# A change to a kernel

A Trainium2 kernel in Tile for eight cores. Each change is traced through the code before it is run; then its result is given, and at the end why.

## The inputs

From the reference program:

~~~python
kernel_name = 'mk_seq_preln_d1_jaxref_r8_27410b'
~~~

The reference program's inputs, by name, type and shape, before any split over the cores:

~~~text
L0_attn_hidden_states: bfloat16 [4, 512, 256]
L0_attn_norm1_w: bfloat16 [256]
L0_attn_in_proj_w: bfloat16 [256, 1288]
L0_attn_conv_w: bfloat16 [768, 4]
L0_attn_conv_b: bfloat16 [768]
L0_attn_dt_bias: bfloat16 [8]
L0_attn_A_log: bfloat16 [8]
L0_attn_D_param: bfloat16 [8]
L0_attn_mixer_norm_w: bfloat16 [512]
L0_attn_out_proj_w: bfloat16 [512, 256]
L0_attn_norm2_w: bfloat16 [256]
L0_attn_gate_w: bfloat16 [256, 704]
L0_attn_up_w: bfloat16 [256, 704]
L0_attn_down_w: bfloat16 [704, 256]
L0_ffn_gate_w: bfloat16 [256, 8]
L0_ffn_w1: bfloat16 [8, 256, 896]
L0_ffn_w2: bfloat16 [8, 896, 256]
L0_ffn_w3: bfloat16 [8, 256, 896]
~~~

## The kernel

This version passes the check below. Lines that stand in the diff are not repeated here, as marked.

~~~python
import concourse.bass as bass
import concourse.tile as tile
from concourse import mybir
from concourse.replica_groups import get_cc_xor_peer_info
F32 = mybir.dt.float32
BF = mybir.dt.bfloat16
I32 = mybir.dt.int32
ALU = mybir.AluOpType
ACT = mybir.ActivationFunctionType
AX = mybir.AxisListType
ENG = mybir.EngineType
NE = 8
CAP = 96
N_ARMS = 256
def input_shard_spec():
    return {"L0_attn_hidden_states": (("core_a", "core_b"), None, None)}
def kernel(tc, ins, outs):
# ... lines 18 to 24 stand in the diff
        tc.sbuf_pool(name="r", bufs=3) as rp,
        tc.psum_pool(name="ps", bufs=7) as pp,
        tc.psum_pool(name="pacc", bufs=1) as pa,
    ):
        def W(shape, dt, name):
            return wp.tile(shape, dt, name=name)
        def A(shape, dt, name, tag=None):
            return ap_.tile(shape, dt, name=name, tag=tag or name)
        def PS(shape=(128, 512), dt=F32):
            return pp.tile(list(shape), dt, name="ps", tag="ps")
        def rsqrt(dst, src, eps, name):
            n = dst.shape[1]
            x = A([128, n], F32, name + "_x")
            y = A([128, n], I32, name + "_y")
            t = A([128, n], F32, name + "_t")
            yf = y[:].bitcast(F32)
            def half(o):
                return [lambda: nc.vector.tensor_tensor(t[:], yf, yf, ALU.mult),
                        lambda: nc.vector.scalar_tensor_tensor(t[:], t[:], -0.5, x[:], ALU.mult, ALU.mult),
                        lambda: nc.vector.scalar_tensor_tensor(o, t[:], 1.5, yf, ALU.add, ALU.mult)]
            return [lambda: nc.vector.tensor_scalar(x[:], src, float(eps), None, ALU.add),
                    lambda: nc.vector.tensor_scalar(y[:], x[:].bitcast(I32), -0.5, float(0x5F3759DF), ALU.mult, ALU.add),
                    *half(yf), *half(dst)]
# ... lines 48 to 53 stand in the diff
        inw_src = g["in_proj_w"].rearrange("(k p) n -> p k n", p=128)
        Q.dma_start(out=inw[:, :, 512:1288], in_=inw_src[:, :, 512:1288])
        convw = W([128, 6, 4], BF, "convw")
# ... lines 57 to 62 stand in the diff
            eng.dma_start(out=t[:], in_=src[:].unsqueeze(0).to_broadcast((128, n)))
            return t
        def mask(name, dt, op, cm, step, base, n=128):
            t = W([128, n], dt, name)
            P.memset(t[:], 1.0)
            P.affine_select(out=t[:], in_=t[:], compare_op=op, fill=0.0, base=base,
                            pattern=[[step, n]], channel_multiplier=cm)
            return t
# ... lines 71 to 124 stand in the diff
        Q.dma_start(out=wg[:, :, 0:704], in_=g["gate_w"].rearrange("(k p) n -> p k n", p=128))
        Q.dma_start(out=wu[:, :, 0:704], in_=g["up_w"].rearrange("(k p) n -> p k n", p=128))
        Q.dma_start(out=wd[:, 0:5, :], in_=g["down_w"][0:640].rearrange("(k p) n -> p k n", p=128))
        Q.dma_start(out=wd[0:64, 5, :], in_=g["down_w"][640:704])
        fgw = W([128, 2, 8], BF, "fgw")
        Q.dma_start(out=fgw[:], in_=g["f_gate_w"].rearrange("(k p) n -> p k n", p=128))
        w1, w3, w2 = [], [], []
        for e in range(NE):
            w1.append(W([128, 2, 896], BF, f"w1_{e}"))
            w3.append(W([128, 2, 896], BF, f"w3_{e}"))
            w2.append(W([128, 7, 256], BF, f"w2_{e}"))
        def load_expert(e):
            Q.dma_start(out=w1[e][:], in_=g["f_w1"][e].rearrange("(k p) n -> p k n", p=128))
            Q.dma_start(out=w3[e][:], in_=g["f_w3"][e].rearrange("(k p) n -> p k n", p=128))
            Q.dma_start(out=w2[e][:], in_=g["f_w2"][e].rearrange("(k p) n -> p k n", p=128))
        load_expert(0)
        s_send = A([128, 512], BF, "s_send")
# ... lines 142 to 149 stand in the diff
        acc = pa.tile([128, 2, 256], F32, name="acc")
        def warm(n, cols=256):
            for _ in range(n):
                T.matmul(acc[:].rearrange("p a b -> p (a b)")[:, 0:cols], zero[:, 0:128], zero[:, 0:cols], start=True, stop=True)
        def own(c):
            return xb[:, bass.ds(hb * 2 + c, 1), :].rearrange("p a d -> p (a d)")
        with (
            tc.collective(replica_groups=[list(range(8))], shared_outs=[s_recv[:], gath[:]], sems=2) as cc,
        ):
            st = A([128, 3, 6], F32, "st")
            mv = A([128, 3, 2], F32, "mv")
            for c in range(2):
                V.bn_stats(st[:, c, :], own(c))
            for c in range(2):
                V.bn_aggr(mv[:, c, :], st[:, c, :])
            V.bn_stats(st[:, 2, :], xb[:, 1, :])
            V.bn_aggr(mv[:, 2, :], st[:, 2, :])
            sc = A([128, 3], F32, "sc")
            r1 = A([128, 2], F32, "r1")
# ... lines 169 to 187 stand in the diff
            for i, c in ((1, 0), (2, 1), (0, 2)):
                for k in range(2):
                    T.transpose(hTp[:, k, 128 * i:128 * i + 128], h[:, c, 128 * k:128 * k + 128], ident[:])
            hT = A([128, 2, 260], BF, "hT")
# ... lines 192 to 197 stand in the diff
                for k in range(2):
                    T.matmul(dtp[:, c, :], hT[:, k, 4 + 128 * c:132 + 128 * c], inw[:, k, 1280:1288],
                             start=(k == 0), stop=(k == 1))
            def bcc(t, n=2):
                return t[:].unsqueeze(1).to_broadcast((128, n, 8))
            v = A([128, 2, 8], F32, "v")
            ex = A([128, 2, 8], F32, "ex")
            wv = A([128, 2, 8], F32, "wv")
            ln = A([128, 2, 8], F32, "ln")
            tt = A([128, 2, 8], F32, "tt")
            dt = A([128, 2, 8], F32, "dt")
            dA = A([128, 2, 8], F32, "dA")
            dAb = A([128, 2, 8], BF, "dAb")
            xbc = A([128, 6, 260], BF, "xbc", "b3b")
            def proj(t, eng):
                p = PS([128, 260])
                for k in range(2):
                    T.matmul(p[:], inw[:, k, 512 + 128 * t:640 + 128 * t], hT[:, k, :], start=(k == 0), stop=(k == 1))
                (V.tensor_copy if eng is V else S.copy)(xbc[:, t, :], p[:])
            V.tensor_tensor(v[:], dtp[:], bcc(dtb), ALU.add)
            mkdiag(1)
# ... lines 219 to 261 stand in the diff
                        T.matmul(p[:, 128 * t:128 * t + 128], xbc[:, t, 128 * c + 1 + j:128 * c + 129 + j],
# ... lines 263 to 274 stand in the diff
            V.tensor_tensor(dte[:, 1, :], dte[:, 0, :], e23[:, 1, 1, :], ALU.mult)
            def hbc(s):
# ... lines 277 to 293 stand in the diff
            gm = A([128, 2, 128], BF, "gm")
            V.tensor_tensor(gm[:], gp[:], tri_le[:].unsqueeze(1).to_broadcast((128, 2, 128)), ALU.mult)
            for arm in tc.SwitchCoreId([ENG.Pool], n=N_ARMS):
                peer = get_cc_xor_peer_info(arm.logical, 1, node_id_4=arm.node_id_4)
                cc.remote_dma(s_recv[:], s_send[:], remote_sem=cc.sems[0], pid=peer.peer_pid,
                              routing_id=peer.peer_routing_id, dma_engine_mask=peer.peer_dma_mask)
                cc.wait_inc(cc.sems[0], peer.peer_dma_mask.bit_count(), acquire=[s_recv[:]])
            P.tensor_tensor(xdec[:, 0], xs[:, 0], hbc(dte[:, 0, :]), ALU.mult)
            dummy = A([128, 16], BF, "dummy")
            Q.dma_start(out=dummy[:], in_=s_recv[:, 0:16])
            for e in range(1, NE):
                load_expert(e)
            sz = A([128, 4, 256], BF, "sz")
            for tp in range(2):
                p = PS([128, 2, 256])
                for i in range(2):
                    t = 2 * tp + i
                    for k in range(2):
                        T.matmul(p[:, i, :], inw[:, k, 128 * t:128 * t + 128], hT[:, k, 4:260],
# ... lines 313 to 318 stand in the diff
                c, lo = q // 2, 4 * (q % 2)
                p = PS([128, 4, 128])
                T.matmul(p[:], lhs[:], ta[:, c, :, lo:lo + 4].rearrange("p t h -> p h t"), start=True, stop=True)
# ... lines 322 to 370 stand in the diff
            h1 = A([128, 2, 256], F32, "h1")
            rr = A([128, 2], F32, "rr")
            ss2 = A([128, 2], F32, "ss2")
            rs1 = A([128, 2], F32, "rs1")
            junk = A([128, 2, 256], BF, "junk")
# ... lines 376 to 386 stand in the diff
                for t in range(4):
                    T.matmul(ops[c][:], gT[:, t, cs(c)], wout[:, t, :], start=(t == 0), stop=(t == 3))
            for c in range(2):
                for t in range(4):
                    T.matmul(ssp[:, c:c + 1], sq[:, t, cs(c)], ones[:, 0:1], start=(t == 0), stop=(t == 3))
            warm(3)
            S.activation(rr[:], ssp[:], ACT.Ln, bias=epsn[:, 0:1])
            S.activation(rr[:], rr[:], ACT.Exp, scale=-0.5)
            for c in range(2):
                V.scalar_tensor_tensor(h1[:, c, :], ops[c][:], rr[:, c:c + 1], res[:, c, :], ALU.mult, ALU.add)
                S.activation(junk[:, c, :], h1[:, c, :], ACT.Square, accum_out=ss2[:, c:c + 1])
            S.activation(rs1[:], ss2[:], ACT.Ln, bias=epsn[:, 1:2])
            S.activation(rs1[:], rs1[:], ACT.Exp, scale=-0.5)
            warm(10)
            S.preload_act_table_set("silu_and_others")
            gwf = W([128, 2, 8], F32, "gwf")
            gms = W([128, 8], F32, "gms")
            V.tensor_copy(gwf[:], fgw[:])
            h2p = PS([128, 2, 256], BF)
            for c in range(2):
                V.tensor_scalar(h2[:, c, :], h1[:, c, :], rs1[:, c:c + 1], None, ALU.mult)
                P.tensor_tensor(xhr[:, c, :], h1[:, c, :], xown[:, c, :], ALU.add)
                for k in range(2):
                    T.transpose(h2p[:, k, cs(c)], h2[:, c, 128 * k:128 * k + 128], ident[:])
            h2T = A([128, 2, 256], BF, "h2T")
            V.tensor_scalar(h2T[:, 0, :], h2p[:, 0, :], n2w32[:, 0:1], None, ALU.mult)
            V.tensor_scalar(h2T[:, 1, :], h2p[:, 1, :], n2w32[:, 1:2], None, ALU.mult)
            gmp = PS([128, 8])
            for k in range(2):
                T.matmul(gmp[:], ones32[:], gwf[:, k, :], start=(k == 0), stop=(k == 1))
            V.tensor_scalar(gms[:], gmp[:], 1.0 / 256, None, ALU.mult)
            V.tensor_tensor(gwf[:], gwf[:], gms[:].unsqueeze(1).to_broadcast((128, 2, 8)), ALU.subtract)
            aT = A([128, 6, 256], BF, "aT", "b3c")
            for q in range(3):
                pg = PS([128, 2, 256])
                pu = PS([128, 2, 256])
                for p, w in ((pg, wg), (pu, wu)):
                    for i in range(2):
                        t = 2 * q + i
                        for k in range(2):
                            T.matmul(p[:, i, :], w[:, k, 128 * t:128 * t + 128], h2T[:, k, :], start=(k == 0), stop=(k == 1))
                sg = rp.tile([128, 2, 256], BF, name="sg")
                S.activation(sg[:], pg[:], ACT.Silu)
                V.tensor_tensor(aT[:, 2 * q:2 * q + 2, :], pu[:], sg[:], ALU.mult)
            x2 = A([128, 2, 256], F32, "x2")
            x2p = PS([128, 2, 256])
            x2T = A([128, 2, 256], F32, "x2T")
            for c in range(2):
                p = PS([128, 256])
                for t in range(6):
                    T.matmul(p[:], aT[:, t, cs(c)], wd[:, t, :], start=(t == 0), stop=(t == 5))
                V.tensor_tensor(x2[:, c, :], p[:], xhr[:, c, :], ALU.add)
            st2 = A([128, 2, 6], F32, "st2")
            mv2 = A([128, 2, 2], F32, "mv2")
# ... lines 441 to 451 stand in the diff
                    T.matmul(lgp[:, c, :], x2T[:, k, cs(c)], gwf[:, k, :], start=(k == 0), stop=(k == 1))
            for c in range(2):
                V.bn_aggr(mv2[:, c, :], st2[:, c, :])
            newton = rsqrt(rs2[:], mv2[:, :, 1], 1e-5, "rs2")
            for _ in range(4):
                newton.pop(0)()
            m8 = A([128, 2, 8], F32, "m8")
            msk = A([128, 2, 8], BF, "msk")
            for c in range(2):
                V.max(m8[:, c, :], lgp[:, c, :])
            newton.pop(0)()
            for c in range(2):
                V.tensor_scalar(msk[:, c, :], lgp[:, c, :], m8[:, c, 1:2], None, ALU.is_ge)
            newton.pop(0)()
            newton.pop(0)()
            newton.pop(0)()
            posp = PS([128, 3, 8])
            warm(3)
            T.matmul(posp[:, 0, :], tri_le[:], msk[:, 0, :], start=True, stop=True)
            T.matmul(posp[:, 1, :], tri_le[:], msk[:, 1, :], start=True, stop=False)
            T.matmul(posp[:, 1, :], ones[:], msk[:, 0, :], start=False, stop=True)
            T.matmul(posp[:, 2, :], ones[:], msk[:, 0, :], start=True, stop=False)
            T.matmul(posp[:, 2, :], ones[:], msk[:, 1, :], start=False, stop=True)
            pos = A([128, 2, 8], F32, "pos")
            V.tensor_tensor(pos[:], posp[:, 0:2, :], msk[:], ALU.mult)
            nmr = A([128, 1], F32, "nmr")
            V.scalar_tensor_tensor(nmr[:], mv2[:, 1, 0:1], -1.0, rs2[:, 1:2], ALU.mult, ALU.mult)
            S.activation(xn2[:, 1, :], x2[:, 1, :], ACT.Identity, scale=rs2[:, 1:2], bias=nmr[:])
            V.tensor_scalar(xn2[:, 0, :], x2[:, 0, :], mv2[:, 0, 0:1], rs2[:, 0:1], ALU.subtract, ALU.mult)
            warm(4)
            G = A([128, 2, NE, CAP], BF, "G", "b3a")
            xg = A([128, 2, NE, CAP], BF, "xg", "b3b")
            GT = A([128, NE, 2, 128], BF, "GT", "b4b")
            gs = A([128, NE], F32, "gs")
            def onehot(e):
                for c in range(2):
                    V.tensor_scalar(G[:, c, e, :], iota1[:], pos[:, c, e:e + 1], None, ALU.is_equal)
            def gather(e):
                p = PS([128, 2, CAP])
                for k in range(2):
                    for c in range(2):
                        T.matmul(p[:, k, :], xn2[:, c, 128 * k:128 * k + 128], G[:, c, e, :], start=(c == 0), stop=(c == 1))
                S.copy(xg[:, :, e, :], p[:])
            def flip(e):
                p = PS([128, 2, 128], BF)
                for c in range(2):
                    T.transpose(p[0:CAP, c, :], G[:, c, e, :], ident[:])
                S.copy(GT[0:CAP, e], p[0:CAP])
            he = [None] * NE
            ys = [None] * NE
            def up(e):
                he[e] = rp.tile([128, 7, CAP], BF, name="he")
                for lo, hi in ((0, 4), (4, 7)):
                    n = hi - lo
                    p1 = PS([128, n, CAP])
                    p3 = PS([128, n, CAP])
                    for p, w in ((p1, w1[e]), (p3, w3[e])):
                        for t in range(lo, hi):
                            for k in range(2):
                                T.matmul(p[:, t - lo, :], w[:, k, 128 * t:128 * t + 128], xg[:, k, e, :],
                                         start=(k == 0), stop=(k == 1))
                    s1 = rp.tile([128, 4, CAP], BF, name="s1")
                    S.activation(s1[:, 0:n, :], p1[:], ACT.Silu)
                    V.tensor_tensor(he[e][:, lo:hi, :], p3[:], s1[:, 0:n, :], ALU.mult)
            def down(e):
                p = PS([128, 256])
                for t in range(7):
                    T.matmul(p[0:CAP, :], he[e][:, t, :], w2[e][:, t, :], start=(t == 0), stop=(t == 6))
                ys[e] = rp.tile([128, 256], BF, name="y")
                V.tensor_scalar(ys[e][0:CAP, :], p[0:CAP, :], gs[0:CAP, e:e + 1], None, ALU.mult)
            def combine(e):
                for c in range(2):
                    T.matmul(acc[:, c, :], GT[0:CAP, e, c, :], ys[e][0:CAP, :],
                             start=(e == 0 and c == 0), stop=(e == NE - 1), skip_group_check=True)
            msum = A([128, 2], F32, "msum")
            gate = A([128, 2, 8], F32, "gate")
            gateb = A([128, 2, 8], BF, "gateb")
            hr = A([128, 2], F32, "hr")
            mx = A([128, 1], F32, "mx")
            mxi = A([128, 1], I32, "mxi")
            onehot(0)
            gather(0)
            onehot(1)
            gather(1)
            onehot(2)
            V.tensor_tensor(msum[:], m8[:, :, 0], m8[:, :, 1], ALU.add)
            V.tensor_scalar(hr[:], rs2[:], 0.5, None, ALU.mult)
            for c in range(2):
                V.tensor_scalar(gate[:, c, :], lgp[:, c, :], 2.0, msum[:, c:c + 1], ALU.mult, ALU.subtract)
            up(0)
            gather(2)
            flip(0)
            V.reduce_max(mx[:], posp[:, 2, :], AX.X)
# ... lines 545 to 568 stand in the diff
            for c in range(2):
                V.tensor_tensor(osb[:, c, :], acc[:, c, :], x2[:, c, :], ALU.add)
            for arm in tc.SwitchCoreId([ENG.Pool], n=N_ARMS):
                rank = arm.logical % 8
                base = arm.logical - rank
                if rank:
                    peer = get_cc_xor_peer_info(arm.logical, rank, node_id_4=arm.node_id_4)
                    cc.remote_dma(gath[:, rank, :], osb[:].rearrange("p a b -> p (a b)"), remote_sem=cc.sems[1],
                                  pid=peer.peer_pid, routing_id=peer.peer_routing_id, dma_engine_mask=peer.peer_dma_mask)
                else:
                    total = sum(get_cc_xor_peer_info(base + r, r, node_id_4=arm.node_id_4).peer_dma_mask.bit_count()
                                for r in range(1, 8))
                    P.tensor_copy(gath[:, 0, :], osb[:].rearrange("p a b -> p (a b)"))
                    cc.wait_inc(cc.sems[1], total, acquire=[gath[:]])
        of = out[:, :, :].flatten_outer_dims().rearrange("(r c p) d -> p r c d", c=2, p=128)
        gv = gath[:].rearrange("p r (c d) -> p r c d", c=2)
        Q.dma_start(out=of[:, 0:4], in_=gv[:, 0:4])
        S.dma_start(out=of[:, 4:8], in_=gv[:, 4:8])
        ctx_m.__exit__(None, None, None)
~~~

## The check

Each version is built for the chip and then run in the instruction-level simulator with its race detector on. The run must end, and the outputs must be finite and agree with the reference within bounds. A version can fail by a data race, a semaphore race, a deadlock, NaN or inf, wrong values, a read of memory that it has not written, or a refusal by the build. The simulator fills memory that was never written with NaN and refuses most reads of bytes that still belong to an earlier tile. Tile gives a tile its slot at its first write; tiles of one tag take their slots in the order in which the code first writes them, while other ready work may be reordered; a deadlock over slots is found when the kernel is built. The race detector takes semaphore waits and drains, with what follows from them, as order. Queue order serves between TensorE's matmuls and transposes, except in the row-tile case below; on another engine it does not order a compute instruction's write after an earlier compute instruction's read, whatever the distance. It also counts as data races, when nothing orders them, two engines on one PSUM bank and 32-partition quadrant, reads included; two matmuls from different row tiles of one tiling mode into one bank and quadrant; and two Pool instructions in which different Q7 cores both read or both write the same 16 partitions, the cores being counted from each operand's start partition. A wait on an engine's compute instruction covers its earlier compute instructions. Most reads of SBUF or PSUM bytes last written under another tensor's name are refused, padding included.

## Change 1, to the kernel above

~~~diff
--- before.py
+++ after.py
@@ -18,7 +18,6 @@
     nc = tc.nc
     out = outs[0]
     g = {k.replace("L0_attn_", "").replace("L0_ffn_", "f_"): v for k, v in ins.items()}
-    hb = nc.vector.snap(nc.vector.partition_id() % 2)
     with (
         tc.sbuf_pool(name="w", bufs=1) as wp,
         tc.sbuf_pool(name="a", bufs=1) as ap_,
@@ -48,6 +47,7 @@
         V, S, T, P, Q = nc.vector, nc.scalar, nc.tensor, nc.gpsimd, nc.sync
         ctx_m = tc.manual_schedule(engines={ENG.PE, ENG.Activation, ENG.DVE, ENG.Pool, ENG.SP})
         ctx_m.__enter__()
+        hb = V.snap(V.partition_id() % 2)
         xb = W([128, 4, 256], BF, "xb")
         Q.dma_start(out=xb[:], in_=g["hidden_states"][0].rearrange("(j p) d -> p j d", p=128))
         inw = W([128, 2, 1288], BF, "inw")
@@ -57,6 +57,8 @@
         S.dma_start(out=convw[:], in_=g["conv_w"].rearrange("(t p) j -> p t j", p=128))
         n1w = W([128, 2], BF, "n1w")
         S.dma_start(out=n1w[:], in_=g["norm1_w"].rearrange("(k p) -> p k", p=128))
+        mnw = W([128, 4], BF, "mnw")
+        n2w = W([128, 2], BF, "n2w")
         S.preload_act_table_set("natural_log_exp_and_others")
         def bc_row(eng, name, src, n):
             t = W([128, n], BF, name)
@@ -71,54 +73,44 @@
         zero = W([128, 512], BF, "zero")
         V.memset(zero[:], 0.0)
         eps_sc = W([128, 2], F32, "eps")
-        P.memset(eps_sc[:, 0:1], 1e-11 / (1.0 + 1e-6))
-        P.memset(eps_sc[:, 1:2], 1e-5)
         epsn = W([128, 2], F32, "epsn")
-        P.memset(epsn[:, 0:1], 512e-6)
-        P.memset(epsn[:, 1:2], 256e-6)
-        flag = W([128, 2], F32, "flag")
-        P.memset(flag[:, 0:1], 0.0)
-        P.memset(flag[:, 1:2], 1.0)
+        flag = W([128, 2, 2], F32, "flag")
         ident = mask("ident", BF, ALU.is_equal, 1, -1, 0)
+        for t, i, val in ((eps_sc, 0, 1e-11 / (1.0 + 1e-6)), (eps_sc, 1, 1e-5), (epsn, 0, 512e-6), (epsn, 1, 256e-6)):
+            P.memset(t[:, i:i + 1], val)
+        for i in range(2):
+            for j in range(2):
+                P.memset(flag[:, i, j:j + 1], float(i == j))
         tri_le = mask("tri_le", BF, ALU.is_ge, -1, 1, 0)
         dtb = bc_row(P, "dtb", g["dt_bias"], 8)
         alog = bc_row(P, "alog", g["A_log"], 8)
         trix = W([128, 128, 8], BF, "trix")
+        sflag = A([128, 2], F32, "sflag")
+        V.tensor_copy(sflag[:], flag[:, bass.ds(1 - hb, 1), :].rearrange("p a b -> p (a b)"))
         V.tensor_copy(trix[:], tri_le[:].unsqueeze(2).to_broadcast((128, 128, 8)))
-        convw32 = W([128, 6, 4], F32, "convw32")
-        V.tensor_copy(convw32[:], convw[:])
-        diag = W([128, 6, 4, 128], BF, "diag")
-        def mkd(eng, t, j):
-            eng.tensor_scalar(diag[:, t, j, :], ident[:], convw32[:, t, j:j + 1], None, ALU.mult)
-        for t in (0, 1):
-            for j in range(4):
-                mkd(P, t, j)
-        cbT = W([128, 2], BF, "cbT")
-        P.dma_start(out=cbT[:], in_=g["conv_b"][512:768].rearrange("(k p) -> p k", p=128))
         tri_gt32 = mask("tri_gt32", F32, ALU.is_gt, 1, -1, 0)
         ones32 = W([128, 128], F32, "ones32")
         P.memset(ones32[:], 1.0)
+        row0 = mask("row0", BF, ALU.is_equal, 1, 0, 0)
+        cbrow = W([128, 512], BF, "cbrow")
+        P.memset(cbrow[:].bitcast(F32), 0.0)
+        P.dma_start(out=cbrow[0:1, :], in_=g["conv_b"][0:512].unsqueeze(0))
+        convw32 = W([128, 6, 4], F32, "convw32")
+        diag = W([128, 6, 4, 128], BF, "diag")
+        def mkd(eng, t, j):
+            if eng is S:
+                S.mul(diag[:, t, j, :], ident[:], convw32[:, t, j:j + 1])
+            else:
+                eng.tensor_scalar(diag[:, t, j, :], ident[:], convw32[:, t, j:j + 1], None, ALU.mult)
+        cbT = W([128, 2], BF, "cbT")
+        P.dma_start(out=cbT[:], in_=g["conv_b"][512:768].rearrange("(k p) -> p k", p=128))
+        dbc = bc_row(P, "dbc", g["D_param"], 8)
         tri_gt = mask("tri_gt", BF, ALU.is_gt, 1, -1, 0)
         ones = W([128, 128], BF, "ones")
         P.memset(ones[:], 1.0)
-        row0 = mask("row0", BF, ALU.is_equal, 1, 0, 0)
-        cbrow = W([128, 512], BF, "cbrow")
-        V.memset(cbrow[:], 0.0)
-        P.dma_start(out=cbrow[0:1, :], in_=g["conv_b"][0:512].unsqueeze(0))
-        dbc = bc_row(P, "dbc", g["D_param"], 8)
-        mnw = W([128, 4], BF, "mnw")
-        P.dma_start(out=mnw[:], in_=g["mixer_norm_w"].rearrange("(k p) -> p k", p=128))
-        n2w = W([128, 2], BF, "n2w")
-        P.dma_start(out=n2w[:], in_=g["norm2_w"].rearrange("(k p) -> p k", p=128))
         wg = W([128, 2, 768], BF, "wg")
         wu = W([128, 2, 768], BF, "wu")
         wd = W([128, 6, 256], BF, "wd")
-        P.memset(wg[:, :, 704:768], 0.0)
-        P.memset(wu[:, :, 704:768], 0.0)
-        P.memset(wd[64:128, 5, :], 0.0)
-        ident32 = mask("ident32", F32, ALU.is_equal, 1, -1, 0)
-        iota1 = W([128, CAP], BF, "iota1")
-        P.iota(iota1[:], pattern=[[1, CAP]], base=1, channel_multiplier=0, allow_small_or_imprecise_dtypes=True)
         Q.dma_start(out=inw[:, :, 0:512], in_=inw_src[:, :, 0:512])
         wout0 = W([128, 4, 256], BF, "wout0")
         Q.dma_start(out=wout0[:], in_=g["out_proj_w"].rearrange("(k p) n -> p k n", p=128))
@@ -142,8 +134,18 @@
         s_recv = A([128, 512], BF, "s_recv")
         osb = A([128, 2, 256], BF, "osb")
         gath = A([128, 8, 512], BF, "gath")
+        for j in range(4):
+            mkd(P, 1, j)
         P.memset(gath[:].rearrange("p a b -> p (a b)").bitcast(F32), 0.0)
-        diags = [(t, j) for t in (4, 5, 2, 3) for j in range(4)]
+        P.dma_start(out=mnw[:], in_=g["mixer_norm_w"].rearrange("(k p) -> p k", p=128))
+        P.dma_start(out=n2w[:], in_=g["norm2_w"].rearrange("(k p) -> p k", p=128))
+        P.memset(wg[:, :, 704:768], 0.0)
+        P.memset(wu[:, :, 704:768], 0.0)
+        P.memset(wd[64:128, 5, :], 0.0)
+        ident32 = mask("ident32", F32, ALU.is_equal, 1, -1, 0)
+        iota1 = W([128, CAP], BF, "iota1")
+        P.iota(iota1[:], pattern=[[1, CAP]], base=1, channel_multiplier=0, allow_small_or_imprecise_dtypes=True)
+        diags = [(t, j) for t in (0, 4, 2, 3) for j in range(4)]
         def mkdiag(n):
             for _ in range(min(n, len(diags))):
                 mkd(V, *diags.pop(0))
@@ -169,19 +171,18 @@
             var = mv[:, :, 1]
             S.activation(sc[:], var, ACT.Ln, bias=eps_sc[:, 0:1])
             S.activation(sc[:], sc[:], ACT.Exp, scale=-0.5)
-            S.activation(r1[:], mv[:, 0:2, 1], ACT.Ln, bias=eps_sc[:, 1:2])
-            S.activation(r1[:], r1[:], ACT.Exp, scale=-0.5)
+            for j in range(2):
+                mkd(S, 5, j)
             negA = A([128, 8], F32, "negA")
             S.activation(negA[:], alog[:], ACT.Exp)
             n1w32 = W([128, 2], F32, "n1w32")
             V.tensor_scalar(n1w32[:], n1w[:], (1.0 + 1e-6) ** -0.5, None, ALU.mult)
-            sflag = A([128, 1], F32, "sflag")
-            V.tensor_copy(sflag[:], flag[:, bass.ds(1 - hb, 1)])
+            V.tensor_copy(convw32[:], convw[:])
             mkdiag(2)
             h = A([128, 3, 256], BF, "h")
             for c in range(2):
                 V.tensor_scalar(h[:, c, :], own(c), mv[:, c, 0:1], sc[:, c:c + 1], ALU.subtract, ALU.mult)
-            V.tensor_scalar(sc[:, 2:3], sc[:, 2:3], flag[:, bass.ds(hb, 1)], None, ALU.mult)
+            V.tensor_tensor(sc[:, 2:3], sc[:, 2:3], sflag[:, 0:1], ALU.mult)
             V.tensor_scalar(h[:, 2, :], xb[:, 1, :], mv[:, 2, 0:1], sc[:, 2:3], ALU.subtract, ALU.mult)
             hTp = PS([128, 2, 384], BF)
             warm(12, 512)
@@ -192,6 +193,9 @@
             mkdiag(4)
             V.tensor_scalar(hT[:, 0, :], hTp[:, 0, 124:384], n1w32[:, 0:1], None, ALU.mult)
             S.mul(hT[:, 1, :], hTp[:, 1, 124:384], n1w32[:, 1:2])
+            for j in range(2, 4):
+                mkd(S, 5, j)
+            S.activation(r1[:], mv[:, 0:2, 1], ACT.Ln, bias=eps_sc[:, 1:2])
             warm(3)
             dtp = PS([128, 2, 8])
             for c in range(2):
@@ -219,43 +223,45 @@
             V.scalar_tensor_tensor(tt[:], v[:], -1.0, v[:], ALU.mult, ALU.min)
             S.activation(ex[:], tt[:], ACT.Exp)
             mkdiag(2)
-            proj(4, V)
+            proj(0, V)
             V.tensor_scalar(wv[:], ex[:], 1.0, None, ALU.add)
             S.activation(ln[:], wv[:], ACT.Ln)
             mkdiag(1)
             V.scalar_tensor_tensor(tt[:], wv[:], 1.0, ex[:], ALU.subtract, ALU.subtract)
             mkdiag(1)
             V.scalar_tensor_tensor(tt[:], v[:], 0.0, tt[:], ALU.max, ALU.subtract)
-            proj(5, S)
+            proj(1, S)
             mkdiag(1)
             V.tensor_tensor(dt[:], ln[:], tt[:], ALU.add)
             mkdiag(1)
             V.scalar_tensor_tensor(dA[:], dt[:], -1.0, bcc(negA), ALU.mult, ALU.mult)
             V.tensor_copy(dAb[:], dA[:])
-            proj(0, V)
+            proj(4, V)
             e23p = PS([128, 2, 16])
             T.matmul(e23p[:, 0, :], tri_gt32[:], dA[:].rearrange("p a b -> p (a b)"), start=True, stop=True)
             T.matmul(e23p[:, 1, :], ones32[:], dA[:].rearrange("p a b -> p (a b)"), start=True, stop=True)
             e23 = A([128, 2, 2, 8], F32, "e23")
             S.activation(e23[:].rearrange("p a b c -> p a (b c)"), e23p[:], ACT.Exp)
-            proj(1, S)
-            mkdiag(2)
-            proj(2, V)
-            proj(3, S)
+            S.activation(r1[:], r1[:], ACT.Exp, scale=-0.5)
+            proj(2, S)
+            proj(3, V)
+            proj(5, S)
             S.preload_act_table_set("silu_and_others")
             mkdiag(24)
+            ta = A([128, 2, 128, 8], BF, "ta", "b4a")
+            V.tensor_tensor(ta[:, 0], trix[:], dAb[:, 0, :].unsqueeze(1).to_broadcast((128, 128, 8)), ALU.mult)
+            DI = W([128, 8, 128], BF, "DI")
+            dbc32 = W([128, 8], F32, "dbc32")
+            V.tensor_copy(dbc32[:], dbc[:])
+            for hh in range(8):
+                V.tensor_scalar(DI[:, hh, :], ident[:], dbc32[:, hh:hh + 1], None, ALU.mult)
             warm(2)
             cb32 = W([128, 2], F32, "cb32")
             V.tensor_copy(cb32[:], cbT[:])
             bT = A([128, 256], BF, "bT")
             cT = A([128, 256], BF, "cT")
-            for t, dst in ((4, bT), (5, cT)):
-                p = PS([128, 256])
-                for j in range(4):
-                    T.matmul(p[:], diag[:, t, j, :], xbc[:, t, 1 + j:257 + j], start=(j == 0), stop=(j == 3))
-                S.activation(dst[:], p[:], ACT.Silu, bias=cb32[:, t - 4:t - 3])
             xs = A([128, 2, 8, 64], BF, "xs")
-            for c in range(2):
+            def conv_x(c):
                 p = PS([128, 512])
                 for t in range(4):
                     for j in range(4):
@@ -263,12 +269,19 @@
                                  diag[:, t, j, :], start=(t == 0 and j == 0), stop=False, skip_group_check=True)
                 T.matmul(p[:], row0[:], cbrow[:], start=False, stop=True, skip_group_check=True)
                 S.activation(xs[:, c].rearrange("p a b -> p (a b)"), p[:], ACT.Silu)
-                if c == 0:
-                    btok = A([128, 2, 128], BF, "btok")
-                    bp = PS([128, 2, 128], BF)
-                    for c2 in range(2):
-                        T.transpose(bp[:, c2, :], bT[:, 128 * c2:128 * c2 + 128], ident[:])
-                    V.tensor_copy(btok[:], bp[:])
+            def conv_bc(t, dst):
+                p = PS([128, 256])
+                for j in range(4):
+                    T.matmul(p[:], diag[:, t, j, :], xbc[:, t, 1 + j:257 + j], start=(j == 0), stop=(j == 3))
+                S.activation(dst[:], p[:], ACT.Silu, bias=cb32[:, t - 4:t - 3])
+            conv_x(0)
+            conv_bc(4, bT)
+            conv_x(1)
+            btok = A([128, 2, 128], BF, "btok")
+            bp = PS([128, 2, 128], BF)
+            for c in range(2):
+                T.transpose(bp[:, c, :], bT[:, 128 * c:128 * c + 128], ident[:])
+            conv_bc(5, cT)
             dte = A([128, 3, 8], F32, "dte")
             V.tensor_tensor(dte[:, 0, :], dt[:, 0, :], e23[:, 0, 0, :], ALU.mult)
             V.tensor_tensor(dte[:, 2, :], dt[:, 1, :], e23[:, 0, 1, :], ALU.mult)
@@ -277,17 +290,16 @@
                 return s.unsqueeze(2).to_broadcast((128, 8, 64))
             xdec = A([128, 3, 8, 64], BF, "xdec", "b3a")
             xdt = A([128, 2, 8, 64], BF, "xdt")
-            for i, c in ((1, 0), (2, 1)):
-                V.tensor_tensor(xdec[:, i], xs[:, c], hbc(dte[:, i, :]), ALU.mult)
+            V.tensor_tensor(xdec[:, 1], xs[:, 0], hbc(dte[:, 1, :]), ALU.mult)
+            V.tensor_copy(btok[:], bp[:])
+            V.tensor_tensor(xdec[:, 2], xs[:, 1], hbc(dte[:, 2, :]), ALU.mult)
             P.tensor_tensor(xdt[:, 0], xs[:, 0], hbc(dt[:, 0, :]), ALU.mult)
             P.tensor_tensor(xdt[:, 1], xs[:, 1], hbc(dt[:, 1, :]), ALU.mult)
             sp = PS([128, 512])
             T.matmul(sp[:], btok[:, 0, :], xdec[:, 1].rearrange("p a b -> p (a b)"), start=True, stop=False)
             T.matmul(sp[:], btok[:, 1, :], xdec[:, 2].rearrange("p a b -> p (a b)"), start=False, stop=True)
-            S.mul(s_send[:], sp[:], sflag[:, 0:1])
-            ta = A([128, 2, 128, 8], BF, "ta", "b4a")
-            for c in range(2):
-                V.tensor_tensor(ta[:, c], trix[:], dAb[:, c, :].unsqueeze(1).to_broadcast((128, 128, 8)), ALU.mult)
+            S.mul(s_send[:], sp[:], sflag[:, 1:2])
+            V.tensor_tensor(ta[:, 1], trix[:], dAb[:, 1, :].unsqueeze(1).to_broadcast((128, 128, 8)), ALU.mult)
             gp = PS([128, 2, 128])
             for c in range(2):
                 T.matmul(gp[:, c, :], bT[:, 128 * c:128 * c + 128], cT[:, 128 * c:128 * c + 128], start=True, stop=True)
@@ -313,6 +325,18 @@
                                  start=(k == 0), stop=(k == 1))
                 S.activation(sz[:, 2 * tp:2 * tp + 2, :], p[:], ACT.Silu)
             S.preload_act_table_set("natural_log_exp_and_others")
+            wout = W([128, 4, 256], BF, "wout")
+            mnw32 = W([128, 4], F32, "mnw32")
+            n2w32 = W([128, 2], F32, "n2w32")
+            V.tensor_scalar(mnw32[:], mnw[:], 512.0 ** 0.5, None, ALU.mult)
+            V.tensor_scalar(n2w32[:], n2w[:], 16.0, None, ALU.mult)
+            for k in range(4):
+                V.tensor_scalar(wout[:, k, :], wout0[:, k, :], mnw32[:, k:k + 1], None, ALU.mult)
+            res = A([128, 2, 256], F32, "res")
+            xown = A([128, 2, 256], BF, "xown")
+            for c in range(2):
+                V.tensor_scalar(res[:, c, :], own(c), mv[:, c, 0:1], r1[:, c:c + 1], ALU.subtract, ALU.mult)
+                V.tensor_copy(xown[:, c, :], own(c))
             Lm = A([128, 2, 8, 128], BF, "Lm", "b4b")
             Ea = A([128, 2, 8, 128], BF, "Ea", "b4c")
             def segs(q, lhs, dst):
@@ -322,49 +346,30 @@
                 S.activation(dst[:, c, lo:lo + 4, :], p[:], ACT.Exp)
             M = A([128, 2, 8, 128], BF, "M", "b4d")
             ce = A([128, 2, 8, 128], BF, "ce")
-            DI = W([128, 8, 128], BF, "DI")
-            dbc32 = W([128, 8], F32, "dbc32")
-            V.tensor_copy(dbc32[:], dbc[:])
-            wout = W([128, 4, 256], BF, "wout")
-            mnw32 = W([128, 4], F32, "mnw32")
-            V.tensor_scalar(mnw32[:], mnw[:], 512.0 ** 0.5, None, ALU.mult)
-            n2w32 = W([128, 2], F32, "n2w32")
-            V.tensor_scalar(n2w32[:], n2w[:], 16.0, None, ALU.mult)
-            for hh in range(8):
-                V.tensor_scalar(DI[:, hh, :], ident[:], dbc32[:, hh:hh + 1], None, ALU.mult)
             yp = [PS([128, 4, 128]) for _ in range(2)]
             def yo(c, hh):
                 return yp[c][64 * (hh % 2):64 * (hh % 2) + 64, hh // 2, :]
             for c in range(2):
                 for hh in range(8):
                     T.matmul(yo(c, hh), xs[:, c, hh, :], DI[:, hh, :], start=(hh < 2), stop=False, skip_group_check=True)
-            res = A([128, 2, 256], F32, "res")
-            xown = A([128, 2, 256], BF, "xown")
-            s0 = A([128, 8, 64], BF, "s0")
-            ced = A([128, 8, 128], BF, "ced")
+            s1d = A([128, 8, 64], F32, "s1d")
+            sprev = A([128, 8, 64], BF, "sprev")
+            P.tensor_tensor(s1d[:], s_recv[:].rearrange("p (a b) -> p a b", b=64), hbc(e23[:, 1, 0, :]), ALU.mult)
             def cs(c):
                 return slice(128 * c, 128 * c + 128)
             for q in range(4):
                 segs(q, tri_gt, Lm)
             s0p = PS([128, 512])
             T.matmul(s0p[:], btok[:, 0, :], xdec[:, 0].rearrange("p a b -> p (a b)"), start=True, stop=True)
-            V.tensor_copy(s0[:].rearrange("p a b -> p (a b)"), s0p[:])
-            for k in range(4):
-                V.tensor_scalar(wout[:, k, :], wout0[:, k, :], mnw32[:, k:k + 1], None, ALU.mult)
             for q in (2, 3, 0, 1):
                 segs(q, ones, Ea)
+            V.tensor_tensor(sprev[:], s0p[:].rearrange("p (a b) -> p a b", b=64), s1d[:], ALU.add)
+            warm(8)
             for c in range(2):
                 V.tensor_tensor(M[:, c], Lm[:, c], gm[:, c, :].unsqueeze(1).to_broadcast((128, 8, 128)), ALU.mult)
                 for hh in range(8):
                     T.matmul(yo(c, hh), xdt[:, c, hh, :], M[:, c, hh, :], start=False, stop=False, skip_group_check=True)
-            V.tensor_tensor(ce[:, 1], Ea[:, 1], cT[:, cs(1)].unsqueeze(1).to_broadcast((128, 8, 128)), ALU.mult)
-            for hh in range(8):
-                T.matmul(yo(1, hh), s0[:, hh, :], ce[:, 1, hh, :], start=False, stop=False, skip_group_check=True)
-            V.tensor_tensor(ce[:, 0], Ea[:, 0], cT[:, cs(0)].unsqueeze(1).to_broadcast((128, 8, 128)), ALU.mult)
-            V.tensor_tensor(ced[:], ce[:, 1], e23[:, 1, 0, :].unsqueeze(2).to_broadcast((128, 8, 128)), ALU.mult)
-            for c in range(2):
-                V.tensor_scalar(res[:, c, :], own(c), mv[:, c, 0:1], r1[:, c:c + 1], ALU.subtract, ALU.mult)
-                V.tensor_copy(xown[:, c, :], own(c))
+            warm(4)
             gT = A([128, 4, 256], BF, "gT")
             sq = A([128, 4, 256], BF, "sq")
             ssp = PS([128, 2])
@@ -376,11 +381,12 @@
             xhr = A([128, 2, 256], F32, "xhr")
             h2 = A([128, 2, 256], BF, "h2")
             ops = [None, None]
-            for c in range(2):
+            for c in (1, 0):
+                V.tensor_tensor(ce[:, c], Ea[:, c], cT[:, cs(c)].unsqueeze(1).to_broadcast((128, 8, 128)), ALU.mult)
                 for hh in range(8):
-                    T.matmul(yo(c, hh), s_recv[:, 64 * hh:64 * hh + 64], ced[:, hh, :] if c else ce[:, 0, hh, :],
+                    T.matmul(yo(c, hh), sprev[:, hh, :] if c else s_recv[:, 64 * hh:64 * hh + 64], ce[:, c, hh, :],
                              start=False, stop=(hh >= 6), skip_group_check=True)
-            for c in range(2):
+            for c in (1, 0):
                 V.tensor_tensor(gT[:, :, cs(c)], yp[c][:], sz[:, :, cs(c)], ALU.mult)
                 S.activation(sq[:, :, cs(c)], gT[:, :, cs(c)], ACT.Square)
                 ops[c] = PS([128, 256])
@@ -441,11 +447,11 @@
             rs2 = A([128, 2], F32, "rs2")
             xn2 = A([128, 2, 256], BF, "xn2")
             lgp = PS([128, 2, 8])
-            warm(2)
             for c in range(2):
                 for k in range(2):
                     T.transpose(x2p[:, k, cs(c)], x2[:, c, 128 * k:128 * k + 128], ident32[:])
                 S.copy(x2T[:, :, cs(c)], x2p[:, :, cs(c)])
+                warm(2)
                 V.bn_stats(st2[:, c, :], x2[:, c, :])
             for c in range(2):
                 for k in range(2):
@@ -545,24 +551,28 @@
             V.tensor_scalar(mxi[:], mx[:], float(CAP), None, ALU.is_gt)
             for c in range(2):
                 S.activation(gate[:, c, :], gate[:, c, :], ACT.Tanh, scale=hr[:, c:c + 1])
-            for e in range(3, 8):
-                onehot(e)
             V.tensor_scalar(gate[:], gate[:], 0.5, 0.5, ALU.mult, ALU.add)
             V.tensor_tensor(gateb[:], gate[:], msk[:], ALU.mult)
-            for e in range(1, NE):
+            onehot(3)
+            up(1)
+            for e in range(4, 8):
+                onehot(e)
+            gather(3)
+            flip(1)
+            gsp = PS([128, NE])
+            for e in range(2, NE):
                 up(e)
                 if e + 2 < NE:
                     gather(e + 2)
                 flip(e)
-                if e == 1:
-                    gsp = PS([128, NE])
+                if e == 2:
                     for e2 in range(NE):
                         for c in range(2):
                             T.matmul(gsp[0:CAP, e2:e2 + 1], G[:, c, e2, :], gateb[:, c, e2:e2 + 1], start=(c == 0), stop=(c == 1))
                     V.tensor_copy(gs[0:CAP, :], gsp[0:CAP, :])
+                    down(0)
                 down(e - 1)
-                if e > 1:
-                    combine(e - 2)
+                combine(e - 2)
             combine(NE - 2)
             down(NE - 1)
             combine(NE - 1)
~~~

### Trace

1. Hunks in order.
- `hb` snap moves inside the manual schedule, on Vector.
- `mnw`, `n2w` are created earlier, without a write.
- Setup: `flag` becomes [128,2,2]; `sflag` becomes [128,2], copied by Vector; `convw32` and `diag` keep their tiles, but the line `V.tensor_copy(convw32[:], convw[:])` and the early `mkd(P, t, j)` calls go; `mkd` gains a Scalar branch; the memset of `cbrow` moves to Pool as F32.
- Before the memset of `gath`: `mkd(P, 1, j)` for j = 0..3; then the moved DMAs, memsets, `ident32`, `iota1`; `diags` becomes (0, 4, 2, 3).
- Statistics: `r1` activations are replaced by `mkd(S, 5, j)` for j = 0, 1; `V.tensor_copy(convw32[:], convw[:])` appears; `sc[:, 2:3]` uses `sflag`.
- After `hT`: `mkd(S, 5, j)` for j = 2, 3, and the Ln for `r1`.
- Projections, convolutions, `ta`, `DI` and `btok` are reordered; tag `ps` usage changes order.
- `wout`, `res` and `xown` move up; `s0`/`ced` become `s1d`/`sprev`.
- Final y order is (1, 0), `ce` inside that loop; `warm` calls move.
- Expert loop: `up(1)` is taken out, `down(0)` delayed, `gsp` first written at e = 2.

2. `hb`. Is it used before it exists? Its first use is `flag[:, bass.ds(1 - hb, 1), :]`, later in the code, and on Vector; `own(c)` is also read there by Vector. The snap precedes both.

3. `flag` and `sflag`. `P.memset(flag[:, i, j:j + 1], float(i == j))` gives row 0 = [1, 0] and row 1 = [0, 1]. For hb = 0, `sflag` takes row 1: `sflag[:, 0:1]` = 0, `sflag[:, 1:2]` = 1. The old values were `flag[:, hb]` = 0 and `flag[:, 1 - hb]` = 1. For hb = 1 both swap in step. The values agree, and the four memsets stand before the copy.

4. `convw32`. Who writes it before its first read? In the new code the creation is `convw32 = W([128, 6, 4], F32, "convw32")`, with no write after it. Its old copy is among the removed lines. The only writer left is `V.tensor_copy(convw32[:], convw[:])` in the statistics hunk, after `negA` and `n1w32`.

Readers run through `mkd`, which is called directly and not deferred: `eng.tensor_scalar(diag[:, t, j, :], ident[:], convw32[:, t, j:j + 1], None, ALU.mult)`. First trip: `mkd(P, 1, 0)` reads `convw32[:, 1, 0:1]`, placed before `P.memset(gath...)`. The last of that loop reads `convw32[:, 1, 3:4]`. All four are in the code ahead of the collective block, hence ahead of the Vector copy.

Next, `mkd(S, 5, 0)` and `mkd(S, 5, 1)` read `convw32[:, 5, 0:1]` and `[:, 5, 1:2]`, on the Scalar queue just after the `sc` activations. They too stand before the copy.

5. Could something make these reads follow the copy? Dependencies are taken from the accesses in code order. At the Pool read no earlier write of `convw32` exists, so there is no producer to wait for. When the copy comes, it is a write after six reads, so any edge runs from the readers to the copy, the opposite of what is needed. The engines are independent, as the Trainium skill's architecture page says, and meet only through semaphores; no line here sends Pool or Scalar behind Vector for this value.

Could a different tile supply the bytes? `convw` (BF) is loaded by `S.dma_start(out=convw[:], ...)`, but that is another tensor under another name. Pool `w` has bufs=1 and each name is its own tag, so nothing else fills `convw32`. The slot itself is given only at the first write, which comes later than the read in the code. So six reads take bytes that nothing has written.

6. What would that do downstream? `diag[:, 1, :, :]` and half of `diag[:, 5]` would carry the unwritten fill into `conv_x` and `conv_bc(5, cT)`. The read itself is met earlier than any such value. The later users, `mkdiag(2)` on Vector for t = 0 and `mkd(S, 5, 2..3)`, come after the copy and are well supplied.

7. Remaining places. `cbrow[:].bitcast(F32)` covers 512 bf16 as 256 words, and the DMA to row 0 follows the memset. `ident` is built before `mkd(P, ...)`. `mnw` and `n2w` are loaded well before `mnw32` and `n2w32`. `mkd(S, ...)` takes an F32 [128,1] pointer scale in SBUF, which the Scalar engine accepts.

8. `diag` coverage: t = 1 by Pool, 5 by Scalar, (0, 4, 2, 3) by Vector, so all six are written before `conv_x(0)`; `mkdiag(24)` drains the list of 16.

9. State algebra. Old chunk 1: s0·ce + s_recv·ce·`e23[:, 1, 0, :]`. New: `sprev` = s0p + s_recv·`e23[:, 1, 0, :]`, multiplied by `ce[:, 1]`. `ones32` makes `e23[:, 1]` equal on every partition, so the factor may move to the state. `s1d` reads `s_recv` on Pool after `cc.wait_inc(..., acquire=[s_recv[:]])`. Pool's operands are all SBUF; `s0p` is read by Vector alone, one PSUM input.

10. Expert slots. `he` has 3 slots: `up(0)`, `up(1)`, `up(2)` fill them, then `down(0)` at e = 2 frees the first before `up(3)`. At e = 2, `down(0)`, `down(1)`, `combine(0)` use two of three `y` slots. At e = 7 `down(6)`, `combine(5)` run, followed by `combine(6)`, `down(7)`, `combine(7)`: all eight combined once. `gsp` takes its bank at its first write, at e = 2, and `gs` is copied before `down(0)` reads it.

11. Weighing. The slot orders and the algebra show nothing wrong. The reads of `convw32` by Pool and then Scalar ahead of its sole writer hold on every schedule, since the code order fixes the dependency direction. The forecast is a read of never-written memory, met first at `mkd(P, 1, 0)`. Less likely is that the build itself stops on the same read, because the tile has no slot yet.

Verdict before the run: it reads memory that it has not written, or goes out of bounds (chance of passing: 4 in 100).

### Result

The version read memory that it had not written, or went out of bounds.

~~~text
concourse.bass_interp.WorkerFailure: Worker process crashed during simulation: 1 (exit code 1), 2 (exit code 1), 3 (exit code 1), 4 (exit code 1), 5 (exit code 1), 6 (exit code 1), 7 (exit code 1), 8 (exit code 1)
Worker 1 raised RuntimeError: Attempt to read data for sbuf tensor convw32_162 (id: 26) accessed memory that's uninitialized
(The other workers' errors are in this exception's `raised`, and on stderr.)
~~~

## Trying a fix

Steps 4 and 5 found this fault: `convw32_162`, named by worker 1, is the tile that `mkd(P, 1, j)` and `mkd(S, 5, 0)`, `mkd(S, 5, 1)` read before its sole writer. Moving that copy ahead of the Pool loop supplies all six reads.

~~~diff
--- before.py
+++ after.py
@@ -135,4 +135,5 @@
         osb = A([128, 2, 256], BF, "osb")
         gath = A([128, 8, 512], BF, "gath")
+        V.tensor_copy(convw32[:], convw[:])
         for j in range(4):
             mkd(P, 1, j)
@@ -178,5 +179,4 @@
             n1w32 = W([128, 2], F32, "n1w32")
             V.tensor_scalar(n1w32[:], n1w[:], (1.0 + 1e-6) ** -0.5, None, ALU.mult)
-            V.tensor_copy(convw32[:], convw[:])
             mkdiag(2)
             h = A([128, 3, 256], BF, "h")
~~~

The copy becomes a producer that every `mkd` call waits for, and `convw` is loaded earlier by Scalar's DMA. Vector's order gains no cycle, and no tile or byte is added. The remaining risk is a second fault hidden by the first, in the reordered `ps` slots, the expert loop or the `sprev` algebra; none shows in the printed lines, so a pass is likely. Chance of passing: 86 in 100.

The patched version passed the check.

The pass confirms that the reads of `convw32` lacked a writer and that the rest of the change holds together in the check; it tests no other hunk alone, and the patched version was not run on a chip. The patch cures the fault, since the six early reads now wait for the copy. It gives up the copy's late place: Vector now waits for the load of `convw` ahead of its first `bn_stats`.

## Why change 1 failed

Before the change the copy stood just after `convw32 = W(...)`, ahead of the first call of `mkd`, so each reader had a producer to wait for.

The rule comes from how Tile tracks accesses in traced order: in straight code, a read traced before any write has no producer to wait for.

A chip would be harmed too (not run): nothing holds Pool or Scalar behind the Vector copy, so six `diag` blocks could be scaled by leftover bytes.

The trace in hindsight. The forecast was right about the kind of failure. Step 4 decided it by placing the sole writer behind its readers, and step 5 by the direction of the dependency.

Step 11's doubt that "the build itself stops" is settled: the build finished, and the simulator workers raised the error on the read. Its "met first at `mkd(P, 1, 0)`" stays open, because the message names the tensor and not the instruction.

The patched version keeps what steps 3, 9 and 10 traced (`sflag`, `sprev`, the expert order), so its pass agrees with them.

To carry over. When a change moves a tile's only write later or hoists helper calls that read it, list every call of the helper in code order, on each engine, and check that the write stands before the first.
